# A change to a kernel

A Trainium2 kernel in Tile for eight cores. Each change is traced through the code before it is run; then its result is given, and at the end why.

## The inputs

From the reference program:

~~~python
kernel_name = 'mk_sandwich_d1_jaxref_r4_856e08'
~~~

The reference program's inputs, by name, type and shape, before any split over the cores:

~~~text
L0_attn_hidden_states: bfloat16 [4, 1024, 512]
L0_attn_W_in: bfloat16 [512, 2048]
L0_attn_b_in: bfloat16 [2048]
L0_attn_conv_w: bfloat16 [4, 1024]
L0_attn_conv_b: bfloat16 [1024]
L0_attn_W_x: bfloat16 [1024, 160]
L0_attn_W_dt: bfloat16 [128, 1024]
L0_attn_b_dt: bfloat16 [1024]
L0_attn_W_out: bfloat16 [1024, 512]
L0_attn_b_out: bfloat16 [512]
L0_attn_a_log: bfloat16 [1024, 16]
L0_attn_d_param: bfloat16 [1024]
L0_ffn_SU_ug: bfloat16 [512]
L0_ffn_SU_dp: bfloat16 [2048]
L0_ffn_Wscale_ug: bfloat16 [4096]
L0_ffn_Wscale_dp: bfloat16 [512]
L0_ffn_W_up: bfloat16 [2048, 512]
L0_ffn_W_gate: bfloat16 [2048, 512]
L0_ffn_W_down: bfloat16 [512, 2048]
~~~

## The kernel

This version passes the check below.

~~~python
import numpy as np
import ml_dtypes
from concourse import mybir
import concourse.bass as bass
AF = mybir.ActivationFunctionType
ALU = mybir.AluOpType
BF = mybir.dt.bfloat16
F32 = mybir.dt.float32
G = [list(range(8))]
W8 = ("core_a", "core_b", "hbm")
EPS = 1e-5
def input_shard_spec():
    return {
        "L0_attn_conv_w": (None, W8),
        "L0_attn_conv_b": (W8,),
        "L0_attn_W_x": (W8, None),
        "L0_attn_W_dt": (None, W8),
        "L0_attn_b_dt": (W8,),
        "L0_attn_a_log": (W8, None),
        "L0_attn_d_param": (W8,),
        "L0_ffn_W_up": (W8, None),
        "L0_ffn_W_gate": (W8, None),
        "L0_ffn_W_down": (W8, None),
        "L0_ffn_Wscale_dp": (W8,),
    }
def _had(n):
    h = np.array([[1.0]], dtype=np.float32)
    while h.shape[0] < n:
        h = np.block([[h, h], [h, -h]])
    return h
def kernel(tc, ins, outs):
    nc = tc.nc
    out = outs[0]
    I = {k.split("_", 2)[2]: v for k, v in ins.items()}
    x = I["hidden_states"]
    consts = np.zeros((128, 384), dtype=np.float32)
    consts[:, 0:128] = np.eye(128)
    consts[:, 128:256] = _had(128)
    consts[np.arange(128), 256 + np.arange(128) % 64] = 1.0
    consts[:, 320:384] = -consts[:, 256:320]
    table = nc.inline_tensor(consts.astype(ml_dtypes.bfloat16), name="consts")
    H4 = _had(4)
    H16 = _had(16)
    pid = nc.sync.partition_id()
    from contextlib import ExitStack
    with ExitStack() as es:
        cp = es.enter_context(tc.sbuf_pool(name="cp", bufs=1))
        wp = es.enter_context(tc.sbuf_pool(name="wp", bufs=2))
        psm = es.enter_context(tc.psum_pool(name="psm", bufs=2))
        psd = es.enter_context(tc.psum_pool(name="psd", bufs=2))
        psy = es.enter_context(tc.psum_pool(name="psy", bufs=1))
        dp = es.enter_context(tc.tile_pool(name="dp", bufs=2, space=bass.MemoryType.DRAM))
        def misc(name, dt=F32, n=512):
            return psm.tile([128, n], dt, name=name, tag="misc")
        cst = cp.tile([128, 384], BF, name="cst")
        nc.scalar.dma_start(out=cst[:], in_=table[:])
        ident, had, mask = cst[:, 0:128], cst[:, 128:256], cst[:, 256:320]
        xo = cp.tile([128, 4, 512], BF, name="xo")
        for b0, b1 in ((0, 1), (1, 4)):
            for h in range(2):
                nc.sync.dma_start(
                    out=xo[64 * h:64 * h + 64, b0:b1, :],
                    in_=x[b0:b1, bass.ds(pid * 64 + 512 * h, 64), :].rearrange("b q f -> q b f"),
                )
            if b0 == 0:
                wi = cp.tile([128, 4, 256], BF, name="wi")
                bi = cp.tile([128, 2], BF, name="bi")
                for g in range(2):
                    nc.sync.dma_start(
                        out=wi[:, :, 128 * g:128 * g + 128],
                        in_=I["W_in"][:, bass.ds(pid * 128 + 1024 * g, 128)].rearrange("(c p) d -> p c d", p=128),
                    )
                for g in range(2):
                    nc.sync.dma_start(out=bi[:, g:g + 1], in_=I["b_in"][bass.ds(pid * 128 + 1024 * g, 128)].rearrange("(p o) -> p o", o=1))
        wuwd = wp.tile([128, 4096], BF, name="wuwd", tag="og", bufs=1)
        wu = wuwd[:, 0:2048].rearrange("p (i f) -> p i f", i=4)
        wdn = wuwd[0:64, 2048:4096]
        wsd = cp.tile([64, 1], BF, name="wsd")
        nc.scalar.dma_start(out=wdn, in_=I["W_down"][:, :])
        nc.scalar.dma_start(out=wsd[:], in_=I["Wscale_dp"][:].rearrange("(p o) -> p o", o=1))
        vec = cp.tile([128, 7], BF, name="vec")
        nc.scalar.dma_start(out=vec[:, 0:4], in_=I["conv_w"][:, :].rearrange("k d -> d k"))
        for j, k in enumerate(("conv_b", "b_dt", "d_param")):
            nc.scalar.dma_start(out=vec[:, 4 + j:5 + j], in_=I[k][:].rearrange("(p o) -> p o", o=1))
        wx = cp.tile([128, 160], BF, name="wx")
        nc.scalar.dma_start(out=wx[:], in_=I["W_x"][:, :])
        wdt = cp.tile([128, 128], BF, name="wdt")
        nc.sync.dma_start(out=wdt[:], in_=I["W_dt"][:, :])
        alog = cp.tile([128, 16], BF, name="alog")
        nc.sync.dma_start(out=alog[:], in_=I["a_log"][:, :])
        wo = cp.tile([128, 8, 512], BF, name="wo")
        bo = cp.tile([1, 512], BF, name="bo")
        fv = cp.tile([128, 38], BF, name="fv")
        wug = [cp.tile([128, 8, 2, 256], BF, name=f"wug{c}") for c in range(4)]
        def late_loads_1():
            nc.sync.dma_start(out=fv[:, 36:38], in_=I["Wscale_ug"][bass.ds(pid * 256 + 2048, 256)].rearrange("(c p) -> p c", p=128))
            nc.sync.dma_start(out=fv[:, 0:4], in_=I["SU_ug"][:].rearrange("(c p) -> p c", p=128))
            nc.sync.dma_start(out=bo[:], in_=I["b_out"][:].rearrange("(o f) -> o f", o=1))
            for j in range(4):
                nc.sync.dma_start(out=wo[:, 2 * j:2 * j + 2, :], in_=I["W_out"][256 * j:256 * j + 256, :].rearrange("(c p) f -> p c f", p=128))
        def late_loads_2():
            for g, k in enumerate(("W_up", "W_gate")):
                nc.sync.dma_start(out=wu[:, 2 * g:2 * g + 2, :], in_=I[k][:, :].rearrange("(i p) f -> p i f", p=128))
            nc.sync.dma_start(out=fv[:, 4:20], in_=I["SU_dp"][:].rearrange("(c p) -> p c", p=128))
            nc.sync.dma_start(out=fv[:, 20:36], in_=I["Wscale_ug"][0:2048].rearrange("(c p) -> p c", p=128))
        nhalf = cp.tile([128, 4], F32, name="nhalf")
        nc.vector.memset(nhalf[:], -0.5)
        ones = cp.tile([1, 128], BF, name="ones")
        nc.vector.memset(ones[:], 1.0)
        hid = [cp.tile([128, 1027], BF, name=f"hid{i}") for i in range(2)]
        for hh in hid:
            nc.vector.memset(hh[:, 0:3], 0.0)
        pay = cp.tile([128, 256], BF, name="pay")
        nc.vector.memset(pay[:, 128:256], 0.0)
        vecf = cp.tile([128, 7], F32, name="vecf")
        diag = cp.tile([128, 5, 128], BF, name="diag")
        A = cp.tile([128, 16], F32, name="A")
        mean1 = cp.tile([128, 4], F32, name="mean1")
        nmean1 = cp.tile([128, 4], F32, name="nmean1")
        rstd1 = cp.tile([128, 4], F32, name="rstd1")
        S = {}
        W = {}
        def small(name, n=1):
            return wp.tile([128, n], F32, name=name, tag=name)
        def ln1_stats(b0, b1):
            v1 = small("v1", 4)
            for b in range(b0, b1):
                st = small("st", 6)
                mv = small("mv", 2)
                nc.vector.bn_stats(st[:], xo[:, b, :])
                nc.vector.bn_aggr(mv[:], st[:])
                nc.vector.tensor_copy(mean1[:, b:b + 1], mv[:, 0:1])
                nc.vector.tensor_scalar(v1[:, b:b + 1], mv[:, 1:2], EPS, None, ALU.add)
            nc.gpsimd.tensor_tensor(rstd1[:, b0:b1], v1[:, b0:b1], nhalf[:, b0:b1], ALU.pow)
            nc.vector.tensor_scalar(nmean1[:, b0:b1], mean1[:, b0:b1], -1.0, None, ALU.mult)
        def collective(key, outs_, sems=1):
            c = tc.collective(replica_groups=G, shared_outs=[t if isinstance(t, bass.AP) else t[:] for t in outs_], sems=sems, stream=key)
            S[key] = (c, c.__enter__())
            return S[key][1]
        def close(key):
            S.pop(key)[0].__exit__(None, None, None)
        def warm(k):
            pw = misc("pwarm")
            for _ in range(k):
                nc.tensor.matmul(pw[:, 0:384], ident, cst[:], start=True, stop=True)
        def a_norm(b):
            xn = wp.tile([128, 512], BF, name="xn", tag="xn", bufs=1)
            nc.vector.tensor_scalar(xn[:], xo[:, b, :], mean1[:, b:b + 1], rstd1[:, b:b + 1], ALU.subtract, ALU.mult)
            if b > 1:
                yield 1
            pt = psm.tile([128, 4, 128], BF, name="pt", tag="misc")
            for c in range(4):
                nc.tensor.transpose(pt[:, c, :], xn[:, 128 * c:128 * c + 128], ident)
            xt = wp.tile([128, 4, 128], BF, name="xt", tag="xt", bufs=1)
            nc.scalar.copy(xt[:], pt[:])
            S["xt", b] = xt
        def c1_ready(b):
            if b == 1:
                xg = wug[3][:].rearrange("p r g i -> p (r g i)").rearrange("p (r c q) -> p r c q", r=8, c=4)
            else:
                xg = wp.tile([128, 8, 4, 128], BF, name="xg", tag="xg", bufs=1)[:]
            S["xg", b] = xg
            collective("c1", [xg])
        def c1_go(b):
            cc, xg = S["c1"][1], S["xg", b]
            inc = cc.remote_dma_broadcast_einops(
                xg.rearrange("p r c q -> p r (c q)"), S.pop(("xt", b))[:].rearrange("p c q -> p (c q)"),
                remote_sem=cc.sems[0], repeat="R p f -> S p R f")
            cc.wait_inc(cc.sems[0], inc, acquire=[xg])
            close("c1")
        def a_hid(b):
            hd, xg = hid[b % 2], S["xg", b]
            for h in range(2):
                if h:
                    yield 1
                ph = misc("ph")
                for c in range(4):
                    nc.tensor.matmul(ph[:].rearrange("p (r q) -> p r q", r=8), wi[:, c, 0:128],
                                     xg[:, :, c, 64 * h:64 * h + 64], start=c == 0, stop=c == 3)
                nc.scalar.activation(hd[:, 3 + 512 * h:515 + 512 * h], ph[:], AF.Identity, bias=bi[:, 0:1])
        def a_conv(b):
            hd = hid[b % 2]
            cv = S["cv", b] = wp.tile([128, 8, 2, 64], BF, name="cv", tag="cv")
            pcs = []
            for h in range(2):
                pc = misc("pc")
                for k in range(4):
                    nc.tensor.matmul(pc[:], diag[:, k, :], hd[:, k + 512 * h:k + 512 * h + 512], start=k == 0, stop=k == 3)
                pcs.append(pc)
            yield 1
            for h, pc in enumerate(pcs):
                nc.scalar.activation(cv[:, :, h, :], pc[:].rearrange("p (s q) -> p s q", s=8), AF.Silu, bias=vec[:, 4:5])
        def a_gate(b):
            xg = S.pop(("xg", b))
            sg = S["sg", b] = wp.tile([128, 1024], BF, name="sg", tag="sg")
            for h in range(2):
                pg = misc("pg")
                for c in range(4):
                    nc.tensor.matmul(pg[:].rearrange("p (r q) -> p r q", r=8), wi[:, c, 128:256],
                                     xg[:, :, c, 64 * h:64 * h + 64], start=c == 0, stop=c == 3)
                nc.scalar.activation(sg[:, 512 * h:512 * h + 512], pg[:], AF.Silu, bias=bi[:, 1:2])
        def a_xp(b):
            xp = S["xp", b] = wp.tile([128, 8, 160], BF, name="xp", tag="xp", bufs=1)
            cvr = S["cv", b][:].rearrange("p s h q -> p s (h q)")
            for s0, s1 in ((0, 3), (3, 6), (6, 8)):
                if s0 == 6:
                    yield 1
                pp = misc("pp")
                for s in range(s0, s1):
                    nc.tensor.matmul(pp[:, 160 * (s - s0):160 * (s - s0) + 160], cvr[:, s, :], wx[:], start=True, stop=True)
                src, dst = pp[:, 0:160 * (s1 - s0)], xp[:, s0:s1, :].rearrange("p s f -> p (s f)")
                if b == 0 and s0 == 3:
                    nc.vector.tensor_copy(dst, src)
                else:
                    nc.scalar.copy(dst, src)
        def c2_ready(b):
            S["xr", b] = wp.tile([128, 8, 160], BF, name="xr", tag="xr", bufs=1)
            collective("c2", [S["xr", b]])
        def c2_go(b):
            cc, xr = S["c2"][1], S["xr", b]
            inc = cc.remote_dma_broadcast_einops(xr[:], S.pop(("xp", b))[:], remote_sem=cc.sems[0], rearrange="R p S f -> S p R f")
            cc.wait_inc(cc.sems[0], inc, acquire=[xr[:]])
            close("c2")
        def a_red(b):
            xr = S.pop(("xr", b))
            pr = misc("pr")
            for r in range(8):
                nc.tensor.matmul(pr[:, 0:128], xr[:, r, 0:128], ident, start=r == 0, stop=r == 7)
            for r in range(8):
                nc.tensor.matmul(pr[0:16, 128:256], xr[:, r, 144:160], ident, start=r == 0, stop=r == 7)
            for r in range(8):
                nc.tensor.matmul(pr[:, 256:272], ident, xr[:, r, 128:144], start=r == 0, stop=r == 7)
            yield 1
            nc.scalar.copy(pay[:, 0:128], pr[:, 0:128])
            nc.scalar.copy(pay[0:16, 128:256], pr[0:16, 128:256])
            bm = wp.tile([128, 16], BF, name="bm", tag="bm", bufs=1)
            nc.scalar.copy(bm[:], pr[:, 256:272])
            yield 1
            bd = S["bd", b] = wp.tile([128, 16, 64], BF, name="bd", tag="xp", bufs=1)
            nc.vector.tensor_tensor(bd[:], bm[:, :, None].to_broadcast([128, 16, 64]),
                                    mask[:, None, :].to_broadcast([128, 16, 64]), ALU.mult)
        def c3a_ready(b):
            S["pyg", b] = wp.tile([128, 8, 256], BF, name="pyg", tag="pyg", bufs=1)
            collective("c3a", [S["pyg", b]])
        def c3a_go(b):
            cc, pyg = S["c3a"][1], S["pyg", b]
            inc = cc.remote_dma_broadcast_einops(pyg[:], pay[:], remote_sem=cc.sems[0], repeat="R p f -> S p R f")
            cc.wait_inc(cc.sems[0], inc, acquire=[pyg[:]])
            close("c3a")
        def c3b_ready(b, j0=0, j1=2):
            S["bdg", b] = S.get(("bdg", b), []) + [wp.tile([128, 8, 8, 64], BF, name="bdg", tag="bdg", bufs=3) for _ in range(j0, j1)]
            collective("c3b", S["bdg", b][j0:j1])
        def c3b_go(b, j0=0, j1=2):
            cc, bdg, bd = S["c3b"][1], S["bdg", b], S["bd", b]
            inc = 0
            for j in range(j0, j1):
                inc += cc.remote_dma_broadcast_einops(
                    bdg[j][:].rearrange("p r n t -> p r (n t)"), bd[:, 8 * j:8 * j + 8, :].rearrange("p n t -> p (n t)"),
                    remote_sem=cc.sems[0], repeat="R p f -> S p R f")
            cc.wait_inc(cc.sems[0], inc, acquire=[t[:] for t in bdg[j0:j1]])
            close("c3b")
        def a_cd(b):
            pyg = S["pyg", b]
            cd = S["cd", b] = dp.tile([16, 1024], BF, name="cd", tag="cd")
            for h in range(2):
                nc.sync.dma_start(
                    out=cd[:, 512 * h:512 * h + 512].rearrange("n (r q) -> n r q", r=8),
                    in_=pyg[0:16, :, 128 + 64 * h:192 + 64 * h])
        def a_cb(b, j):
            t = S["cb", b, j] = wp.tile([128, 2, 1024], BF, name="cb", tag="cb", bufs=4)
            nc.sync.dma_start(
                out=t[:].rearrange("p n t -> p (n t)"),
                in_=S["cd", b][2 * j:2 * j + 2, :].rearrange("n t -> (n t)").rearrange("(o f) -> o f", o=1).to_broadcast([128, 2048]))
        def a_delta(b):
            pyg = S["pyg", b]
            dl = S["dl", b] = wp.tile([128, 1024], F32, name="dl", tag="dl")
            if b == 0:
                for i in range(2):
                    pd = misc("pd")
                    nc.tensor.matmul(pd[:].rearrange("p (r q) -> p r q", r=4), wdt[:], pyg[:, 4 * i:4 * i + 4, 0:128], start=True, stop=True)
                    nc.scalar.activation(dl[:].rearrange("p (h r q) -> p h r q", h=2, r=8)[:, :, 4 * i:4 * i + 4, :],
                                         pd[:].rearrange("p (r h q) -> p h r q", r=4, h=2), AF.Softplus, bias=vec[:, 5:6])
                return
            pds = []
            for h in range(2):
                if h and b > 1:
                    yield 1
                pd = misc("pd")
                nc.tensor.matmul(pd[:].rearrange("p (r q) -> p r q", r=8), wdt[:], pyg[:, :, 64 * h:64 * h + 64], start=True, stop=True)
                pds.append(pd)
            for h in range(2):
                nc.scalar.activation(dl[:, 512 * h:512 * h + 512], pds[h][:], AF.Softplus, bias=vec[:, 5:6])
        def a_dx(b):
            dx = S["dx", b] = wp.tile([128, 8, 2, 64], BF, name="dx", tag="yg", bufs=1)
            (nc.vector if b < 2 else nc.gpsimd).tensor_tensor(dx[:].rearrange("p r h q -> p h r q"), S["dl", b][:].rearrange("p (h r q) -> p h r q", h=2, r=8),
                                    S["cv", b][:].rearrange("p r h q -> p h r q"), ALU.mult)
        def a_dxt(b):
            px = psm.tile([128, 8, 128], BF, name="px", tag="misc")
            dxr = S.pop(("dx", b))[:].rearrange("p r h q -> p r (h q)")
            for r in range(8):
                nc.tensor.transpose(px[:, r, :], dxr[:, r, :], ident)
            dxt = S["dxt", b] = wp.tile([128, 8, 128], BF, name="dxt", tag="dxt")
            nc.scalar.copy(dxt[:], px[:])
        def a_dx0():
            S["dx", 0] = wp.tile([128, 8, 2, 64], BF, name="dx", tag="yg", bufs=1)
            for i in range(2):
                nc.vector.tensor_tensor(S["dx", 0][:].rearrange("p r h q -> p h r q")[:, :, 4 * i:4 * i + 4, :],
                                        S["dl", 0][:].rearrange("p (h r q) -> p h r q", h=2, r=8)[:, :, 4 * i:4 * i + 4, :],
                                        S["cv", 0][:].rearrange("p r h q -> p h r q")[:, :, 4 * i:4 * i + 4, :], ALU.mult)
        def a_dxt0():
            dxr = S.pop(("dx", 0))[:].rearrange("p r h q -> p r (h q)")
            dxt = S["dxt", 0] = wp.tile([128, 8, 128], BF, name="dxt", tag="dxt")
            for i in range(2):
                px = psm.tile([128, 4, 128], BF, name="px", tag="misc")
                for r in range(4):
                    nc.tensor.transpose(px[:, r, :], dxr[:, 4 * i + r, :], ident)
                nc.vector.tensor_copy(dxt[:, 4 * i:4 * i + 4, :], px[:])
                if i == 0:
                    yield 1
        def p_up_scale():
            wsg = cp.tile([128, 2], F32, name="wsg")
            nc.vector.tensor_scalar(wsg[:], fv[:, 36:38], float(512 ** -0.5), None, ALU.mult)
            for i in range(2):
                nc.vector.tensor_scalar(wu[:, 2 + i, :], wu[:, 2 + i, :], wsg[:, i:i + 1], None, ALU.mult)
        def p_up_t():
            wos = S["wos"] = wp.tile([128, 4, 2, 256], BF, name="wos", tag="act", bufs=1)
            for c in range(4):
                pw = psm.tile([128, 4, 128], BF, name="pw", tag="misc")
                for i in range(4):
                    nc.tensor.transpose(pw[:, i, :], wu[:, i, 128 * c:128 * c + 128], ident)
                nc.scalar.copy(wos[:, c].rearrange("p g i -> p (g i)"), pw[:].rearrange("p i f -> p (i f)"))
                if c == 1:
                    yield 1
        def c6_ready(j):
            collective(f"c6{j % 2}", [wug[j]])
        def c6_go(j):
            cc = S[f"c6{j % 2}"][1]
            inc = cc.remote_dma_broadcast_einops(
                wug[j][:].rearrange("p r g i -> p r (g i)"), S["wos"][:, j].rearrange("p g i -> p (g i)"),
                remote_sem=cc.sems[0], repeat="R p f -> S p R f")
            cc.wait_inc(cc.sems[0], inc, acquire=[wug[j][:]])
            close(f"c6{j % 2}")
            if j == 3:
                S.pop("wos")
        def p_dn_scale():
            wsf = cp.tile([64, 1], F32, name="wsf")
            nc.vector.tensor_copy(wsf[:], wsd[:])
            nc.vector.tensor_scalar(wdn, wdn, wsf[:, 0:1], None, ALU.mult)
        def p_dn_had(j):
            if j == 0:
                S["bb"] = wp.tile([128, 4, 4, 64], BF, name="bb", tag="fo", bufs=1)
            pw = psm.tile([128, 2, 4, 64], F32, name="pw2", tag="misc")
            for k1 in range(2):
                for c2 in range(4):
                    for c1 in range(4):
                        nc.tensor.matmul(pw[:, k1, c2, :], wdn[:, 128 * (4 * c1 + c2):128 * (4 * c1 + c2) + 128],
                                         cst[0:64, 256:320] if H4[2 * j + k1, c1] > 0 else cst[0:64, 320:384], start=c1 == 0, stop=c1 == 3)
            nc.scalar.copy(S["bb"][:, 2 * j:2 * j + 2].rearrange("p k c o -> p (k c o)"), pw[:].rearrange("p k c o -> p (k c o)"))
        def p_dn_h():
            rsc = cp.tile([128, 16], F32, name="rsc")
            nc.vector.tensor_tensor(rsc[:], fv[:, 4:20], fv[:, 20:36], ALU.mult)
            nc.vector.tensor_scalar(rsc[:], rsc[:], float(2.0 ** -10), None, ALU.mult)
            nhad = wp.tile([128, 512], BF, name="nhad", tag="jk", bufs=1)[:, 0:128]
            nc.vector.tensor_scalar(nhad, had, -1.0, None, ALU.mult)
            yield 1
            wdo = S["wdo"] = wp.tile([128, 16, 64], BF, name="wdo", tag="x1", bufs=2)
            bb = S.pop("bb")
            for h in range(2):
                ph = psm.tile([128, 2, 4, 64], F32, name="phd", tag="misc")
                for k2 in range(2):
                    for c2 in range(4):
                        nc.tensor.matmul(ph[:, k2], had if H4[2 * h + k2, c2] > 0 else nhad, bb[:, :, c2, :], start=c2 == 0, stop=c2 == 3)
                nc.vector.tensor_tensor(wdo[:].rearrange("p (a b) o -> p b a o", a=4)[:, 2 * h:2 * h + 2], ph[:],
                                        rsc[:].rearrange("p (a b) -> p b a", a=4)[:, 2 * h:2 * h + 2, :, None].to_broadcast([128, 2, 4, 64]), ALU.mult)
        def c7_ready():
            W["wdg"] = cp.tile([128, 8, 16, 64], BF, name="wdg")
            collective("c7", [W["wdg"]])
        def c7_go():
            cc, wdg = S["c7"][1], W["wdg"]
            inc = cc.remote_dma_broadcast_einops(
                wdg[:].rearrange("p r c o -> p r (c o)"), S.pop("wdo")[:].rearrange("p c o -> p (c o)"),
                remote_sem=cc.sems[0], repeat="R p f -> S p R f")
            cc.wait_inc(cc.sems[0], inc, acquire=[wdg[:]])
            close("c7")
        def p_hsu():
            suf = cp.tile([128, 8], F32, name="suf")
            nc.vector.tensor_copy(suf[:, 0:4], fv[:, 0:4])
            nc.vector.tensor_scalar(suf[:, 4:8], fv[:, 0:4], -1.0, None, ALU.mult)
            hsu = W["hsu"] = cp.tile([128, 8, 128], BF, name="hsu")
            for j in range(8):
                nc.vector.tensor_scalar(hsu[:, j, :], had, suf[:, j:j + 1], None, ALU.mult)
                if j == 1 or j == 3:
                    yield 1
        ws = cp.tile([128, 8], F32, name="ws")
        def p_wo_sum():
            for j in range(4):
                nc.vector.tensor_reduce(ws[:, 2 * j:2 * j + 2], wo[:, 2 * j:2 * j + 2, :], mybir.AxisListType.X, ALU.add)
        def p_wo():
            nc.vector.tensor_scalar(ws[:], ws[:], 1.0 / 512, None, ALU.mult)
            bs = cp.tile([1, 1], F32, name="bs")
            nc.vector.tensor_reduce(bs[:], bo[:], mybir.AxisListType.X, ALU.add)
            nc.vector.tensor_scalar(bs[:], bs[:], 1.0 / 512, None, ALU.mult)
            nc.vector.tensor_scalar(bo[:], bo[:], bs[:, 0:1], None, ALU.subtract)
            for r in range(8):
                nc.vector.tensor_scalar(wo[:, r, :], wo[:, r, :], ws[:, r:r + 1], None, ALU.subtract)
                if r % 3 == 2:
                    yield 1
        def rstd_of(ss, tag, lag):
            ve = small(tag + "e")
            rs = small(tag + "r")
            if lag:
                yield 1
            nc.vector.tensor_scalar(ve[:], ss[:], 1.0 / 512, EPS, ALU.mult, ALU.add)
            yield 1
            nc.gpsimd.tensor_tensor(rs[:], ve[:], nhalf[:, 0:1], ALU.pow)
            if lag:
                yield 1
            return rs
        def c4_ready(b):
            S["yr", b] = wp.tile([128, 8, 128], BF, name="yr", tag="yr", bufs=1)
            collective("c4", [S["yr", b]])
        def c4_go(b):
            cc, yr = S["c4"][1], S["yr", b]
            inc = cc.remote_dma_broadcast_einops(yr[:], S.pop(("yg", b))[:], remote_sem=cc.sems[0], rearrange="R p S f -> S p R f")
            cc.wait_inc(cc.sems[0], inc, acquire=[yr[:]])
            close("c4")
        def f_mid(b):
            yr = S.pop(("yr", b))
            po = misc("po")
            nc.tensor.matmul(po[:], ones[:], bo[:], start=True, stop=False)
            for r in range(8):
                nc.tensor.matmul(po[:], yr[:, r, :], wo[:, r, :], start=False, stop=r == 7)
                if r == 3:
                    yield 1
            yield 1
            jk = wp.tile([128, 512], BF, name="jk", tag="jk", bufs=1)
            ss = small("ss2")
            nc.scalar.activation(jk[:], po[:], AF.Square, accum_out=ss[:])
            x1 = S["x1", b] = wp.tile([128, 512], F32, name="x1", tag="x1", bufs=2)
            nc.scalar.copy(x1[:], po[:])
            rs2 = yield from rstd_of(ss, "l2", b < 2)
            nc.vector.scalar_tensor_tensor(x1[:], x1[:], rs2[:, 0:1], xo[:, b, :], ALU.mult, ALU.add)
            yield 1
            jk = wp.tile([128, 512], BF, name="jk", tag="jk", bufs=1)
            ss = small("ss3")
            nc.scalar.activation(jk[:], x1[:], AF.Square, bias=nmean1[:, b:b + 1], accum_out=ss[:])
            rs3 = yield from rstd_of(ss, "l3", b < 2)
            xm = wp.tile([128, 512], BF, name="xm", tag="xn", bufs=1)
            nc.vector.tensor_scalar(xm[:], x1[:], mean1[:, b:b + 1], rs3[:, 0:1], ALU.subtract, ALU.mult)
            yield 1
            pt = psm.tile([128, 4, 128], BF, name="pt2", tag="misc")
            for c in range(4):
                nc.tensor.transpose(pt[:, c, :], xm[:, 128 * c:128 * c + 128], ident)
            xt = wp.tile([128, 4, 128], BF, name="xt2", tag="xt", bufs=1)
            nc.scalar.copy(xt[:], pt[:])
            yield 1
            ph = misc("phx")
            for k in range(4):
                for c in range(4):
                    nc.tensor.matmul(ph[:, 128 * k:128 * k + 128], W["hsu"][:, c + (0 if H4[k, c] > 0 else 4), :],
                                     xt[:, c, :], start=c == 0, stop=c == 3)
            hx = S["hx", b] = wp.tile([128, 4, 128], BF, name="hx", tag="hx", bufs=1)
            nc.scalar.copy(hx[:], ph[:].rearrange("p (k q) -> p k q", k=4))
            S["act", b] = wp.tile([128, 16, 128], BF, name="act", tag="act", bufs=1)
        def proj(b, g, grp, pq=None):
            pq = misc("pq") if pq is None else pq
            for j in range(4):
                ch = 4 * grp + j
                for c in range(4):
                    nc.tensor.matmul(pq[:, 128 * j:128 * j + 128],
                                     wug[c][:, ch // 2, g, 128 * (ch % 2):128 * (ch % 2) + 128],
                                     S["hx", b][:, c, :], start=c == 0, stop=c == 3)
            return pq
        def f_gate(b, grp):
            pq = proj(b, 1, grp)
            sf = S["sf", b, grp] = wp.tile([128, 512], BF, name="sf", tag="sf")[:]
            nc.scalar.activation(sf, pq[:], AF.Silu)
        def f_up(b, grp):
            pq = proj(b, 0, grp)
            yield 1
            nc.vector.tensor_tensor(S["act", b][:, 4 * grp:4 * grp + 4, :].rearrange("p c q -> p (c q)"), pq[:],
                                    S.pop(("sf", b, grp)), ALU.mult)
        def f_down(b):
            act = S.pop(("act", b))
            pf = misc("pf")
            for c in range(16):
                nc.tensor.matmul(pf[:].rearrange("p (r o) -> p r o", r=8), act[:, c, :], W["wdg"][:, :, c, :], start=c == 0, stop=c == 15)
                if c % 4 == 3:
                    yield 1
            fo = wp.tile([128, 512], F32, name="fo", tag="fo", bufs=1)
            src = pf
            if b < 3:
                nc.scalar.copy(fo[:], pf[:])
                src = fo
            yield 1
            st = small("st", 6)
            mv = small("mv", 2)
            nc.vector.bn_stats(st[:], src[:])
            nc.vector.bn_aggr(mv[:], st[:])
            ve = small("l4e")
            rs = small("l4r")
            nc.vector.tensor_scalar(ve[:], mv[:, 1:2], EPS, None, ALU.add)
            yield 1
            nc.gpsimd.tensor_tensor(rs[:], ve[:], nhalf[:, 0:1], ALU.pow)
            nc.vector.tensor_scalar(fo[:], src[:], mv[:, 0:1], rs[:, 0:1], ALU.subtract, ALU.mult)
            ob = S["ob", b] = wp.tile([128, 512], BF, name="ob", tag="ob", bufs=1)
            (nc.vector if b > 1 else nc.gpsimd).tensor_tensor(ob[:], fo[:], S.pop(("x1", b))[:], ALU.add)
        def c5_ready(b):
            S["og", b] = wp.tile([128, 8, 512], BF, name="og", tag="og", bufs=1)
            collective("c5", [S["og", b]])
        def c5_go(b):
            cc, og = S["c5"][1], S["og", b]
            inc = cc.remote_dma_broadcast_einops(og[:], S.pop(("ob", b))[:], remote_sem=cc.sems[0], repeat="R p f -> S p R f")
            cc.wait_inc(cc.sems[0], inc, acquire=[og[:]])
            close("c5")
        def f_store(b):
            og = S.pop(("og", b))
            for h in range(2):
                nc.sync.dma_start(
                    out=out[b, 512 * h:512 * h + 512, :].rearrange("(r q) f -> q r f", r=8),
                    in_=og[64 * h:64 * h + 64, :, :])
        def s_exp(g):
            b, n = divmod(g, 16)
            da = S["da", g] = wp.tile([128, 1024], F32, name="da", tag="da", bufs=4)
            nc.scalar.activation(da[:], S["dl", b][:], AF.Exp, scale=A[:, n:n + 1])
        def s_dbx(g):
            b, n = divmod(g, 16)
            pb = S["pb", g] = psd.tile([128, 1024], F32, name="pb", tag="pb")
            dxt, bdg = S["dxt", b], S["bdg", b]
            for r in range(8):
                for h in range(2):
                    nc.tensor.matmul(pb[:, 512 * h + 64 * r:512 * h + 64 * r + 64],
                                     dxt[64 * h:64 * h + 64, r, :], bdg[n // 8][64 * h:64 * h + 64, r, n % 8, :], start=True, stop=True)
        def s_scan(g):
            hs = S["hs", g] = wp.tile([128, 1024], BF, name="hs", tag="hs", bufs=3)
            nc.vector.tensor_tensor_scan(hs[:], S.pop(("da", g))[:], S.pop(("pb", g))[:], 0.0, ALU.mult, ALU.add)
        def s_hc(g, eng):
            b, n = divmod(g, 16)
            hc = S["hc", g] = wp.tile([128, 1024], BF, name="hc", tag="hc", bufs=3)
            eng.tensor_tensor(hc[:], S.pop(("hs", g))[:], S["cb", b, n // 2][:, n % 2, :], ALU.mult)
        def s_sum(g):
            b, n = divmod(g, 16)
            if n == 0:
                ya = S["ya"] = psy.tile([128, 1024], F32, name="ya", tag="ya")
                for h in range(2):
                    nc.tensor.matmul(ya[:, 512 * h:512 * h + 512].rearrange("p (s q) -> p s q", s=8), diag[:, 4, :],
                                     S["cv", b][:, :, h, :], start=True, stop=False)
            hc = S.pop(("hc", g))
            for h in range(2):
                nc.tensor.matmul(S["ya"][:, 512 * h:512 * h + 512], ident, hc[:, 512 * h:512 * h + 512], start=False, stop=n == 15)
        def s_yg(b):
            yg = S["yg", b] = wp.tile([128, 8, 128], BF, name="yg", tag="yg", bufs=1)
            nc.vector.tensor_tensor(yg[:].rearrange("p s (h q) -> p h s q", h=2),
                                    S.pop("ya")[:].rearrange("p (h s q) -> p h s q", h=2, s=8),
                                    S["sg", b][:].rearrange("p (h s q) -> p h s q", h=2, s=8), ALU.mult)
        ET = mybir.EngineType
        with tc.manual_schedule(engines={ET.PE, ET.Activation, ET.DVE, ET.Pool, ET.SP}):
            late_loads_1()
            ln1_stats(0, 1)
            list(a_norm(0))
            c1_ready(0)
            nc.scalar.activation(A[:], alog[:], AF.Exp)
            tiny = cp.tile([128, 1], F32, name="tiny")
            nc.scalar.activation(tiny[:], A[:, 0:1], AF.Silu)
            c1_go(0)
            p_dn_scale()
            p_dn_had(0)
            nc.vector.tensor_copy(vecf[:], vec[:])
            for j in range(5):
                nc.vector.tensor_scalar(diag[:, j, :], ident, vecf[:, (0, 1, 2, 3, 6)[j]:(1, 2, 3, 4, 7)[j]], None, ALU.mult)
            nc.vector.tensor_scalar(A[:], A[:], -1.0, None, ALU.mult)
            ln1_stats(1, 4)
            warm(10)
            list(a_hid(0))
            late_loads_2()
            c2_ready(0)
            list(a_conv(0))
            list(a_xp(0))
            c2_go(0)
            a_gate(0)
            p_wo_sum()
            c3a_ready(0)
            red = a_red(0)
            next(red)
            list(red)
            list(a_norm(1))
            wop = p_wo()
            next(wop)
            next(wop)
            warm(4)
            c3a_go(0)
            c3b_ready(0, 0, 1)
            c3b_go(0, 0, 1)
            c1_ready(1)
            c1_go(1)
            a_cd(0)
            list(a_delta(0))
            for _ in wop:
                pass
            s_exp(0)
            a_dx0()
            hsu = p_hsu()
            next(hsu)
            for _ in a_dxt0():
                next(hsu, None)
            for _ in hsu:
                pass
            s_exp(1)
            s_exp(2)
            for j in range(4):
                a_cb(0, j)
            s_dbx(0)
            c3b_ready(0, 1, 2)
            nc.gpsimd.tensor_copy(tiny[:], S["dxt", 0][:, 0, 0:1])
            c3b_go(0, 1, 2)
            side = {}
            def at(g, f, *a):
                side.setdefault(g, []).append((f, a))
            def run(g):
                todo = sorted(side.pop(g, []), key=lambda e: 0 if e[1] is None else 1 if e[0].__name__.endswith("_go") else 2)
                while todo:
                    f, a = todo.pop(0)
                    it = f if a is None else f(*a)
                    if it is not None:
                        k = next(it, 0)
                        if k:
                            side.setdefault(g + k, []).append((it, None))
            def now(f, *a):
                it = f(*a)
                if it is not None:
                    for _ in it:
                        pass
            at(0, p_up_scale)
            at(1, p_up_t)
            for j in range(4):
                at((8, 13, 24, 29)[j], c6_ready, j)
                at((9, 14, 25, 30)[j], c6_go, j)
            at(2, a_hid, 1)
            at(4, a_conv, 1)
            at(5, a_xp, 1)
            at(6, c2_ready, 1)
            at(7, c2_go, 1)
            at(7, a_gate, 1)
            at(9, a_red, 1)
            at(9, c3a_ready, 1)
            at(10, c3a_go, 1)
            at(11, c3b_ready, 1)
            at(12, c3b_go, 1)
            at(12, a_cd, 1)
            at(12, a_delta, 1)
            at(13, a_dx, 1)
            at(14, a_dxt, 1)
            at(2, p_dn_had, 1)
            at(7, p_dn_h)
            at(26, c7_ready)
            at(27, c7_go)
            at(3, a_norm, 2)
            at(4, c1_ready, 2)
            at(5, c1_go, 2)
            at(9, a_hid, 2)
            at(12, a_conv, 2)
            at(14, a_xp, 2)
            at(15, c2_ready, 2)
            at(16, c2_go, 2)
            for b in (2, 3):
                o = 16 * (b - 1)
                at(o + 2, a_red, b)
                at(o + 3, a_gate, b)
                at(o + 3, c3a_ready, b)
                at(o + 4, c3a_go, b)
                at(o + 6, a_cd, b)
                at(o + 6, a_delta, b)
                at(o + 7, c3b_ready, b)
                at(o + 8, c3b_go, b)
                at(o + 9, a_dx, b)
                at(o + 11, a_dxt, b)
                if b == 2:
                    at(o + 4, a_norm, 3)
                    at(o + 5, c1_ready, 3)
                    at(o + 6, c1_go, 3)
                    at(o + 8, a_hid, 3)
                    at(o + 12, a_conv, 3)
                    at(o + 14, a_xp, 3)
                    at(o + 15, c2_ready, 3)
                    at(o + 16, c2_go, 3)
            for b in range(4):
                for j in range(4, 8):
                    at(16 * b + 2 * j - 7, a_cb, b, j)
                if b < 3:
                    for j in range(4):
                        at(16 * b + 12 + j, a_cb, b + 1, j)
            for b in range(3):
                f = 16 * b + 16
                at(f + 1, c4_ready, b)
                at(f + 2, s_yg, b)
                at(f + 3, c4_go, b)
                at(f + 5, f_mid, b)
                gates, ups, down, c5 = {
                    0: ((20, 20, 25, 25), (21, 23, 26, 27), 28, 35),
                    1: ((17, 17, 20, 20), (18, 19, 21, 22), 23, 29),
                    2: ((13, 13, None, None), (13, 14, None, None), None, None),
                }[b]
                for grp in range(4):
                    if gates[grp]:
                        at(f + gates[grp], f_gate, b, grp)
                    if ups[grp]:
                        at(f + ups[grp], f_up, b, grp)
                if down:
                    at(f + down, f_down, b)
                    at(f + c5, c5_ready, b)
                    at(f + c5 + 1, c5_go, b)
                    at(f + c5 + 4, f_store, b)
            for g in range(64):
                if g + 1 < 64:
                    s_dbx(g + 1)
                s_scan(g)
                if 2 < g < 63:
                    s_sum(g - 3)
                if g == 62:
                    s_sum(60)
                if g == 63:
                    s_sum(61)
                if g == 63:
                    s_hc(g, nc.vector)
                run(g)
                if g + 3 < 64:
                    s_exp(g + 3)
                if g < 63:
                    s_hc(g, nc.gpsimd)
            s_sum(62)
            s_sum(63)
            c4_ready(3)
            s_yg(3)
            c4_go(3)
            while side:
                run(min(side))
            for grp in (2, 3):
                f_gate(2, grp)
            for grp in (2, 3):
                now(f_up, 2, grp)
            mid = f_mid(3)
            next(mid)
            next(mid)
            dn = f_down(2)
            for _ in range(4):
                next(dn)
            for _ in range(4):
                next(mid)
            next(dn)
            next(mid)
            c5_ready(2)
            for _ in dn:
                pass
            c5_go(2)
            f_store(2)
            for _ in mid:
                pass
            pgs = []
            for j in range(2):
                pg2 = psd.tile([128, 2, 512], F32, name="pg2", tag="pb")
                for k in range(2):
                    proj(3, 1, 2 * j + k, pg2[:, k])
                sf2 = wp.tile([128, 2, 512], BF, name="sf2", tag="hc", bufs=3)
                nc.scalar.activation(sf2[:], pg2[:], AF.Silu)
                pgs.append(sf2)
            for grp in range(4):
                S["sf", 3, grp] = pgs[grp // 2][:, grp % 2]
                now(f_up, 3, grp)
            og = wp.tile([128, 8, 512], BF, name="og", tag="og", bufs=1)
            last = tc.collective(replica_groups=G, shared_outs=[og[:]], sems=2, stream="c5")
            cc = last.__enter__()
            now(f_down, 3)
            ob = S.pop(("ob", 3))
            incs = [cc.remote_dma_broadcast_einops(og[:, :, 256 * h:256 * h + 256], ob[:, 256 * h:256 * h + 256],
                                                   remote_sem=cc.sems[h], repeat="R p f -> S p R f") for h in range(2)]
            for h in range(2):
                cc.wait_inc(cc.sems[h], incs[h], acquire=[og[:, :, 256 * h:256 * h + 256]])
            last.__exit__(None, None, None)
            for f in range(2):
                for h in range(2):
                    nc.sync.dma_start(
                        out=out[3, 512 * h:512 * h + 512, 256 * f:256 * f + 256].rearrange("(r q) f -> q r f", r=8),
                        in_=og[64 * h:64 * h + 64, :, 256 * f:256 * f + 256])
~~~

## The check

Each version is built for the chip and then run in the instruction-level simulator with its race detector on. The run must end, and the outputs must be finite and agree with the reference within bounds. A version can fail by a data race, a semaphore race, a deadlock, NaN or inf, wrong values, a read of memory that it has not written, or a refusal by the build. The simulator fills memory that was never written with NaN and refuses most reads of bytes that still belong to an earlier tile. Tile gives a tile its slot at its first write; tiles of one tag take their slots in the order in which the code first writes them, while other ready work may be reordered; a deadlock over slots is found when the kernel is built.

## Change 1, to the kernel above

~~~diff
--- before.py
+++ after.py
@@ -630,17 +630,12 @@
                 if it is not None:
                     for _ in it:
                         pass
-            at(0, p_up_scale)
-            at(1, p_up_t)
-            for j in range(4):
-                at((8, 13, 24, 29)[j], c6_ready, j)
-                at((9, 14, 25, 30)[j], c6_go, j)
-            at(2, a_hid, 1)
-            at(4, a_conv, 1)
+            at(1, a_hid, 1)
+            at(3, a_conv, 1)
+            at(4, a_gate, 1)
             at(5, a_xp, 1)
             at(6, c2_ready, 1)
             at(7, c2_go, 1)
-            at(7, a_gate, 1)
             at(9, a_red, 1)
             at(9, c3a_ready, 1)
             at(10, c3a_go, 1)
@@ -650,22 +645,27 @@
             at(12, a_delta, 1)
             at(13, a_dx, 1)
             at(14, a_dxt, 1)
-            at(2, p_dn_had, 1)
+            at(6, p_dn_had, 1)
             at(7, p_dn_h)
+            at(7, p_up_scale)
+            at(9, p_up_t)
+            for j in range(4):
+                at((12, 13, 24, 29)[j], c6_ready, j)
+                at((13, 14, 25, 30)[j], c6_go, j)
             at(26, c7_ready)
             at(27, c7_go)
-            at(3, a_norm, 2)
-            at(4, c1_ready, 2)
-            at(5, c1_go, 2)
-            at(9, a_hid, 2)
+            at(4, a_norm, 2)
+            at(5, c1_ready, 2)
+            at(6, c1_go, 2)
+            at(10, a_hid, 2)
             at(12, a_conv, 2)
+            at(13, a_gate, 2)
             at(14, a_xp, 2)
             at(15, c2_ready, 2)
             at(16, c2_go, 2)
             for b in (2, 3):
                 o = 16 * (b - 1)
                 at(o + 2, a_red, b)
-                at(o + 3, a_gate, b)
                 at(o + 3, c3a_ready, b)
                 at(o + 4, c3a_go, b)
                 at(o + 6, a_cd, b)
@@ -680,6 +680,7 @@
                     at(o + 6, c1_go, 3)
                     at(o + 8, a_hid, 3)
                     at(o + 12, a_conv, 3)
+                    at(o + 13, a_gate, 3)
                     at(o + 14, a_xp, 3)
                     at(o + 15, c2_ready, 3)
                     at(o + 16, c2_go, 3)
~~~

### Trace

1. The hunks, in order.
 - Hunk 1 removes `p_up_scale` at 0, `p_up_t` at 1 and the old `c6_ready`/`c6_go` slots. `a_hid(1)` goes from 2 to 1, `a_conv(1)` from 4 to 3 and `a_gate(1)` from 7 to 4. It touches tags `misc`, `sg`, `cv`, and `hid[1]`.
 - Hunk 2 moves `p_dn_had(1)` from 2 to 6, `p_up_scale` to 7, `p_up_t` to 9, and the first c6 pair from 8/9 to 12/13. The second pair, previously 13/14, stays there. It touches `wuwd`, `wos` (tag `act`), `bb` (tag `fo`), `wug`.
 - Also in hunk 2, `a_norm(2)`, `c1_ready(2)`, `c1_go(2)` go from 3/4/5 to 4/5/6, `a_hid(2)` from 9 to 10, and `a_gate(2)` is new at 13. In the `(2, 3)` loop the line `at(o + 3, a_gate, b)` goes, so batch 2 loses 19 and batch 3 loses 35.
 - Hunk 3 adds `at(o + 13, a_gate, 3)` under `b == 2`, where o = 16, so 29.

2. Batch 1 projections. `a_hid(1)` writes half 0 at g=1 and half 1 at g=2, since `if h: yield 1`. `a_conv(1)` at 3 reads `hd[:, k + 512 * h:...]`, all of it written by then. It holds two `misc` tiles until its continuation at 4. In `run(4)` continuations sort first (key 0), so both Silu reads of `pcs` precede the new `a_gate(1)`, which needs `misc` slots. `a_xp(1)` at 5 finds `cv` complete. That order closes.

3. Does `a_gate(1)` take `xg` away too early? It does `S.pop(("xg", b))` at 4. `a_hid(1)` finished with `S["xg", b]` at 2, having bound `xg` locally at its start. The same holds for batch 2 (hid at 10 and 11, gate at 13) and batch 3 (hid at 24 and 25, gate at 29). No KeyError arises, and each gate's `xg` was filled by an earlier `c1_go`.

4. The `c1` chain for batch 2: `a_norm(2)` at 4 yields, and its transposes and `xt` copy run at 5. `c1_ready(2)` runs at 5 and `c1_go(2)` at 6. The one `xg` slot was last read by `a_gate(0)`, before the loop. `c1_go(1)` closed stream `c1` before the loop. This stands.

5. The weight preparation: `p_dn_had(1)` at 6 precedes `p_dn_h` at 7, which pops `bb` on its second part at 8. `p_up_scale` at 7 scales `wu[:, 2 + i, :]` before `p_up_t` reads it at 9 and 10. `wos[:, 0]` is written at 9, before `c6_go(0)` at 13. `c6_ready(0)` at 12 opens `c60`, `c6_ready(1)` at 13 opens `c61`, and `c6_ready(2)` at 24 reuses `c60` after its close. `wug[3]`, which held batch 1's `xg`, is last read at 4 and handed to the collective at 29. The `og` slot under `wuwd` is first needed by `c5_ready(0)` at 51. All of this is in order.

6. PSUM `misc` at g=9: `a_red(1)` is queued ahead of `p_up_t` and holds `pr` until its copies at 10, while `p_up_t` uses `pw` twice. With one of the two slots free, the second `pw` can reuse it once the first is copied. Whether slots are taken strictly in rotation is not printed; if so, the second `pw` would wait on `pr`. This stays a doubt only.

7. Now the `sg` tag. `sg = S["sg", b] = wp.tile([128, 1024], BF, name="sg", tag="sg")` has no `bufs`, so the pool's `bufs=2` applies. The first writes come in the order sg0 (before the loop), sg1 (g=4), sg2 (g=13), sg3 (g=29). sg2 therefore needs sg0 or sg1 to be released.
 - The reader of sg0 is `s_yg(0)`: `S["sg", b][:]...ALU.mult` on `nc.vector`, placed by `at(f + 2, s_yg, b)` with f = 16, so g=18.
 - The reader of sg1 is `s_yg(1)` at 34.
 - So the Silu `nc.scalar.activation(sg[:, 512 * h:...], pg[:], AF.Silu, ...)` of batch 2 at g=13 waits for `s_yg(0)` at g=18. Before the change it stood at 19, after that read.

8. Can `s_yg(0)` run while ScalarE stands at that Silu? The region is `tc.manual_schedule(engines={ET.PE, ET.Activation, ET.DVE, ...})`, so ScalarE and VectorE keep the written order. The Trainium skill's page on PSUM states that the ScalarE and VectorE queues are strict FIFO, so neither can pass a waiting instruction.
 - In trip g the loop does `s_scan(g)`, then `run(g)`, then `s_exp(g + 3)`.
 - At g=12 the last exp issued is `s_exp(15)`. At g=13 `run(13)` contains `a_gate(2)`, and `s_exp(16)` is written after it.
 - VectorE, before reaching `s_yg(0)` in `run(18)`, has `s_scan(16)`, `s_scan(17)` and `s_scan(18)` ahead.
 - `s_scan(16)` reads `S.pop(("da", g))`, the tile written by `s_exp(16)`.

9. Could the data of batch 0 be enough? `s_yg(0)` itself needs `ya` through `s_sum(15)`, whose exps are all issued by g=12. A block comes from the queue: `s_scan(16)` stands in front on VectorE and needs ScalarE's `s_exp(16)`.
 - The circle is: Silu into sg2 waits for sg0's release; the release waits for `s_yg(0)`; `s_yg(0)` waits behind `s_scan(16)`; `s_scan(16)` waits for `s_exp(16)`; `s_exp(16)` waits behind the Silu.
 - Every edge is fixed by the written order or by the slot count, so no timing avoids it.

10. The last trip of the moved call: `a_gate(3)` at 29 needs the slot of sg1, read by `s_yg(1)` at 34. `s_scan(32)` comes ahead of that on VectorE and needs `s_exp(32)`, issued after `run(29)`. The same circle forms a second time.

11. Weighing: steps 2 to 5 close, and step 6 is a possibility that would also end as a circular wait. Steps 7 to 10 are certain: two `sg` slots cannot hold three live gates while the third is written before the first is read. A slot deadlock is found when the kernel is built, ahead of any value being computed. The forecast is a deadlock, first at `a_gate(2)` in trip 13.

Verdict before the run: it deadlocks (chance of passing: 3 in 100).

### Result

The version deadlocked.

~~~text
concourse.bass_interp.DeadlockException: Deadlock detected!
Tile sg_1096 (needed by I-1102, InstActivation from kernel.py::201) is waiting for a slot of tag 'sg' (without tag= or offset=, a tile's tag is its name) of pool 'wp' (bufs=2); all of that tag's slots are held by sg_328, sg_641.
Tile px_1138 (needed by I-1139, InstMatmult from kernel.py::301) is waiting for a slot of tag 'misc' of pool 'psm' (bufs=2); all of that tag's slots are held by pg_1097, pg_1103.
Tile cb_1194 (needed by I-1195, InstDMACopy from kernel.py::271) is waiting for a slot of tag 'cb' (without tag= or offset=, a tile's tag is its name) of pool 'wp' (bufs=4); all of that tag's slots are held by cb_1060, cb_1109, cb_1160, cb_808.
Tile hc_1198 (needed by I-1199, InstTensorTensor from kernel.py::540) is waiting for a slot of tag 'hc' (without tag= or offset=, a tile's tag is its name) of pool 'wp' (bufs=3); all of that tag's slots are held by hc_1064, hc_1113, hc_1164.
If the tiles on a line above must be live at the same time, raise bufs= for their tag or give some of them another tag.
Core 0, ins I-1108, InstActivation from kernel.py::201 deadlocked waiting for instruction I-1102, InstActivation from kernel.py::201 to start in instruction I-1108
Core 0, ins I-1112, InstActivation from kernel.py::525 deadlocked waiting for instruction I-1108, InstActivation from kernel.py::201 to start in instruction I-1112
Core 0, ins I-1140, InstMatmult from kernel.py::301 deadlocked waiting for instruction I-1139, InstMatmult from kernel.py::301 to start in instruction I-1140
Core 0, ins I-1141, InstMatmult from kernel.py::301 deadlocked waiting for instruction I-1140, InstMatmult from kernel.py::301 to start in instruction I-1141
Core 0, ins I-1143, InstMatmult from kernel.py::301 deadlocked waiting for instruction I-1140, InstMatmult from /opt
~~~

## Trying a fix

Steps 7 to 9 found it: sg_1096, written by I-1102, is the third gate, blocked by sg_328 and sg_641; the px, cb and hc lines follow. Step 10's `at(o + 13, a_gate, 3)` repeats it. Each gate must follow the old reader; a third buffer would add 2048 bytes to nearly full SBUF.

~~~diff
--- before.py
+++ after.py
@@ -660,5 +660,5 @@
             at(10, a_hid, 2)
             at(12, a_conv, 2)
-            at(13, a_gate, 2)
+            at(19, a_gate, 2)
             at(14, a_xp, 2)
             at(15, c2_ready, 2)
@@ -681,5 +681,5 @@
                     at(o + 8, a_hid, 3)
                     at(o + 12, a_conv, 3)
-                    at(o + 13, a_gate, 3)
+                    at(o + 19, a_gate, 3)
                     at(o + 14, a_xp, 3)
                     at(o + 15, c2_ready, 3)
~~~

Gate 2 runs in trip 19, after `s_yg(0)` in 18; gate 3 in trip 35, after `s_yg(1)` in 34. Two `sg` slots suffice. Batch 2's `xg` is then held until 19, still before `c1_ready(3)` at 21. The risk left is `misc` in trip 9, where `pr` stays live across two `pw` tiles; one free slot can serve both. The moved batch 1 projections and weight preparation stay, and no tile grows, so a pass is likely. Chance of passing: 90 in 100.

The patched version passed the check.

The run confirms that the gates at 19 and 35 close no circle over the `sg` slots and that `misc` in trip 9 builds; the patched version was not run on a chip. The try's sentence that each gate must follow the old reader is stricter than the rule: a gate written before that reader only waits, provided that nothing the reader depends on is queued behind the gate. The patch cures the fault for the check. It gives up the early gates of batches 2 and 3 and keeps that of batch 1. No run tested the try's claim of nearly full SBUF, nor either moved line alone.

## Why change 1 failed

A third tile of a two-slot tag may be written only where the last reader of one of the first two does not depend on work queued behind that write. This follows from the stated slot rule and the written order of the engines. Before the change `at(o + 3, a_gate, b)` protected both gates: it gave 19 and 35, and `at(f + 2, s_yg, b)` gave 18 and 34, so each gate stood one trip after the read that frees its slot.

On a chip. The build stops while the instructions are being ordered, so no program exists and nothing reaches a chip.

The trace in hindsight. Steps 7 to 9 decided it, and their circle holds.

Step 6 rested on an unprinted slot rotation. The patched version keeps `a_red(1)` and `p_up_t` at 9 and passes, so that doubt is no deadlock. The second circle, in step 10, was not shown on its own: the build stopped at the first. The patched version has neither.

To carry over. When a change moves a tile's first write earlier in a manually ordered schedule, count the live tiles of its tag against `bufs`, and check whether the slot's last reader depends on work queued behind that write.
